# A change to a kernel

A Trainium2 kernel in raw Bass. Each change is traced through the code before it is run; then its result is given, and at the end why.

## The kernel

This version passes the check below. Parts that the changes do not touch are left out, as marked.

~~~python
from contextlib import ExitStack
import concourse.bass as bass
from concourse import mybir
F32 = mybir.dt.float32
F32R = mybir.dt.float32r
U32 = mybir.dt.uint32
ALU = mybir.AluOpType
ACT = mybir.ActivationFunctionType
AX = mybir.AxisListType
P = 128
TILES = 4
BLOCK = P * TILES
HALVES = 2
TAPS = 4
FP4 = 16
EPS = 1e-5
ROUND = 1.5 * 2.0 ** 22
EXPONENT = 0x7F800000
JUST_BELOW = 1.0 - 2.0 ** -24
SIXTH = 1.0 / 6.0
# ... lines 21 to 28 left out
    def __init__(self, sem, per, unit=1):
        self.sem, self.per, self.unit = sem, per, unit
        self.credit = per * unit
    def at(self, place, n=None):
        n = self.per - 1 if n is None else n
        return self.sem, place.count(self.per * self.unit, (self.per + n + 1) * self.unit)
# ... lines 35 to 44 left out
        self.before = list(self.per)
# ... lines 46 to 58 left out
        signal, ahead, n = self.read_by[self.order[b][i - 1]]
# ... lines 60 to 63 left out
def build(nc, u, in_proj_w, conv_w, conv_b, dt_bias, A_log, D_skip, x_norm_w, x_norm_b, rms_w,
          out_proj_w, w_gate, w_up, w_down, out):
    SEQS, LEN, DIM = u.shape
    INNER = out_proj_w.shape[1]
    HEADS = A_log.shape[0]
    FF = w_gate.shape[0]
    CONV = conv_w.shape[0]
    STATE = (CONV - INNER) // 2
    KT = DIM // P
    ZT = INNER // P
    XT = CONV // P
    assert LEN == HALVES * BLOCK and INNER == HEADS * P and HEADS == ZT and 2 * STATE == P
    MT = ZT + XT + 1
    DT0 = INNER + CONV
    FT = -(-FF // P)
    FR = FF - (FT - 1) * P
    FH = FF // 2
    WB = DIM // FP4
    HB = FF // FP4
    u_rows = u.rearrange("s (f t p) d -> s f p t d", p=P, t=TILES)
    out_rows = out.rearrange("s (f t p) d -> s f p t d", p=P, t=TILES)
    with ExitStack() as ctx:
        def sb(name, shape, dt=F32):
# ... lines 87 to 93 stand in the diff
        wdown_t = sb("wdown_t", [P, FT, DIM])
        wout_t = sb("wout_t", [P, ZT, DIM])
        ident = sb("ident", [P, P])
        upto = sb("upto", [P, P])
        after = sb("after", [P, P])
        ones = sb("ones", [P, P])
# ... lines 100 to 106 stand in the diff
        a_bc = sb("a_bc", [P, HEADS])
        dtb4 = sb("dtb4", [HEADS, 1])
        diag4 = sb("diag4", [HEADS, HEADS])
        dtb_bc = sb("dtb_bc", [P, HEADS])
        bias = sb("bias", [P, MT])
        bias_tap = sb("bias_tap", [P, XT])
        round_bias = sb("round_bias", [P, 1])
        nsq = sb("nsq", [P, MT + 2])
        u_in = sb("u_in", [P, 2, TILES, DIM])
        stats = sb("stats", [P, TILES, 6])
        mv = sb("mv", [P, TILES, 2])
        ve = sb("ve", [P, TILES])
        rstd1 = sb("rstd1", [P, TILES])
        ve2 = sb("ve2", [P, TILES])
        rstd2 = sb("rstd2", [P, TILES])
        rstd12 = sb("rstd12", [P, TILES])
        u2n = sb("u2n", [P, TILES, DIM])
        xv = sb("xv", [P, TILES * DIM])
        xn = xv[:, :].rearrange("p (t d) -> p t d", t=TILES)
        xe = sb("xe", [P, TILES * DIM])
        xs = sb("xs", [P, TILES * WB])
        xrs = sb("xrs", [P, TILES * WB])
        u2t = [sb("u2t_hi", [P, KT, BLOCK], F32R), sb("u2t_lo", [P, KT, BLOCK], F32R)]
        xqt = [sb("xqt_hi", [P, KT, BLOCK], F32R), sb("xqt_lo", [P, KT, BLOCK], F32R)]
        dtr = sb("dtr", [P, TILES * HEADS])
# ... lines 132 to 146 left out
        before = sb("before", [P, XT, TAPS - 1])
# ... lines 148 to 165 left out
        hs = sb("hs", [P, 2, HB])
        hrs = sb("hrs", [P, 2, HB])
        ht = sb("ht", [P, 2, FT, P])
        att_flat = att[:, :, :, :].rearrange("p a h i -> p (a h i)")
        xdt_flat = xdt[:, :, :, :].rearrange("p a h i -> p (a h i)")
# ... lines 171 to 177 stand in the diff
            jobs.append((name, turns[0]))
            turns.append(turns.pop(0))
        def ffn_jobs(t):
            for j in range(2):
                job("gate", t, j)
# ... lines 183 to 252 left out
        readers, reads = [], [0, 0]
# ... lines 254 to 259 left out
        def signal(name, per, unit=1):
            return Signal(sem(name), per, unit)
# ... lines 262 to 264 left out
        consts_done = sem("consts_done")
        norm_in = sem("norm_in")
        norm_root = sem("norm_root")
# ... lines 268 to 270 left out
        waited = sem("waited")
        moved = [sem("moved_by_dve"), sem("moved_by_act")]
        weight_hi = sem("weight_hi")
        loaded = signal("loaded", 1, 16)
        stored = signal("stored", 1, 16)
        c_moved = signal("c_moved", 1, 16)
        stats_done = signal("stats_done", TILES)
        mv_done = signal("mv_done", 1)
        var2_done = signal("var2_done", 1)
        rstd12_done = signal("rstd12_done", 1)
        xn_done = signal("xn_done", 1)
        xamax_done = signal("xamax_done", 1)
        xs_done = signal("xs_done", 1)
        xrs_done = signal("xrs_done", 1)
        xscale_done = signal("xscale_done", 1)
        xe_done = signal("xe_done", 1)
        xt_done = signal("xt_done", 3)
# ... lines 288 to 293 stand in the diff
        lost_done = signal("lost_done", 1)
        dt_rest_done = signal("dt_rest_done", 1)
        dt_done = signal("dt_done", 1)
        da_done = signal("da_done", 1)
        da_hi_done = signal("da_hi_done", 1)
        da_lo_done = signal("da_lo_done", 1)
        groups = [(0, 1), (2, 3, 4)]
        assert sum(len(group) for group in groups) == XT
        tap_done = signal("tap_done", XT * (TAPS - 1))
        h_done = signal("h_done", TILES * 2)
        hamax_done = signal("hamax_done", TILES)
        hs_done = signal("hs_done", TILES)
        hrs_done = signal("hrs_done", TILES)
# ... lines 307 to 318 left out
        xc_round = signal("xc_round", 1)
# ... lines 320 to 324 left out
        u2n_done = signal("u2n_done", 1)
# ... lines 326 to 336 left out
        rstd1_done = signal("rstd1_done", 1)
        rstd2_done = signal("rstd2_done", 1)
        xv_done = signal("xv_done", 1)
# ... lines 340 to 375 left out
        def tap_of(at, n, j):
            group = groups[n > groups[0][-1]]
            return tap_done.at(at, group[0] * (TAPS - 1) + len(group) * j + n - group[0])
# ... lines 379 to 381 left out
        def _(sp):
            for s in (loaded, stored, c_moved):
                sp.sem_inc(s.sem, s.credit)
            sp.dma_start(u_in[:, 0], u_rows[0, 0]).then_inc(loaded.sem, 16)
            sp.wait_ge(zeros_done, 1)
            sp.dma_start(raw_gate[:, 0:FT - 1], w_gate[0:(FT - 1) * P, :].rearrange("(m p) d -> p m d", p=P)).then_inc(weights_in, 16)
            sp.dma_start(raw_gate[0:FR, FT - 1], w_gate[(FT - 1) * P:FF, :]).then_inc(weights_in, 16)
            sp.dma_start(raw_up[:, 0:FT - 1], w_up[0:(FT - 1) * P, :].rearrange("(m p) d -> p m d", p=P)).then_inc(weights_in, 16)
            sp.dma_start(raw_up[0:FR, FT - 1], w_up[(FT - 1) * P:FF, :]).then_inc(weights_in, 16)
            sp.dma_start(raw_down, w_down.rearrange("(m p) d -> p m d", p=P)).then_inc(weights_in, 16)
# ... lines 392 to 397 stand in the diff
                    sp.wait_ge(*stored.at(at.plus(-1)))
                    sp.sem_inc(waited, 1)
                    src = u_rows[at.seq, 1] if h == 0 else u_rows[at.seq + 1, 0]
                    sp.dma_start(u_in[:, (h + 1) % 2], src).then_inc(loaded.sem, 16)
                sp.wait_ge(*xc_done.at(at, 0))
                sp.sem_inc(waited, 1)
                sp.wait_ge(*ce_done.at(at.plus(-1)))
                sp.sem_inc(waited, 1)
                sp.wait_ge(*bank.filled(at.plus(-1), "score", TILES - 1))
                sp.dma_start(ct[:, :], xc[STATE:P, XT - 1, :]).then_inc(c_moved.sem, 16)
                sp.wait_ge(*out_done.at(at))
                sp.sem_inc(waited, 1)
                sp.dma_start(out_rows[at.seq, h], u_in[:, h]).then_inc(stored.sem, 16)
            blocks(sp, body)
            sp.wait_ge(*stored.at(Place(SEQS - 1, 1)))
        @blk.tensor
        def _(pe):
            for b in range(8):
                pe.sem_inc(bank.filled_sem[b], bank.per[b])
            pe.wait_ge(consts_done, 4)
            pe.wait_ge(raw_ready, 3)
            for n, (srcs, width, rows, dst) in enumerate(moves):
                b, i = bank.setup[n]
                if n >= 8:
                    pe.wait_ge(moved[readers[n - 8][0]], readers[n - 8][1])
                for q, src in enumerate(srcs):
                    mm = nc.tensor.transpose(banks[b][0:rows, q * P:(q + 1) * P], src, ident[:, :])
                mm.then_inc(bank.filled_sem[b], 1)
            b, i = bank.setup[len(moves)]
            pe.wait_ge(raw_ready, 4)
            pe.wait_ge(moved[0], reads[0])
            pe.wait_ge(moved[1], reads[1])
            nc.tensor.matmul(banks[b][:, 0:HEADS], ones[0:HEADS, :], diag4[:, :], start=True, stop=True).then_inc(bank.filled_sem[b], 1)
            pe.wait_ge(moved[0], reads[0] + 1)
            def turn(at, name, source, ready):
                for k in range(KT):
                    pe.wait_ge(*ready.at(at))
                    pe.wait_ge(*bank.emptied(at.plus(-1), "next", name, k))
                    for t in range(TILES):
                        mm = nc.tensor.transpose(banks[bank.of("next", name, k)][:, t * P:(t + 1) * P],
                                                 source[:, t, k * P:(k + 1) * P], ident[:, :])
                    mm.then_inc(bank.filled_sem[bank.of("next", name, k)], 1)
            def thrice(w_hi, w_lo, x):
                return [(k, wt, part_) for k in range(KT) for wt, part_ in ((w_hi, x[0]), (w_lo, x[0]), (w_hi, x[1]))]
            def in_proj(at, b, emptied, col):
                pe.wait_ge(*emptied)
                for n, (k, wt, x) in enumerate(thrice(win_hi, win_lo, u2t)):
                    mm = nc.tensor.matmul(banks[b][:, :], wt[:, k, col:col + P], x[:, k, :],
                                          start=(n == 0), stop=(n == 3 * KT - 1))
                mm.then_inc(bank.filled_sem[b], 1)
            def ffn_up(at, t):
                for j in range(2):
                    for name, c0 in (("gate", j * FH), ("up", FF + j * FH)):
                        b = bank.of(name, t, j)
                        pe.wait_ge(*bank.emptied(at, name, t, j))
                        for n, (k, wt, x) in enumerate(thrice(wgu_hi, wgu_lo, xqt)):
                            mm = nc.tensor.matmul(banks[b][:, 0:FH], x[:, k, t * P:(t + 1) * P],
                                                  wt[:, k, c0:c0 + FH], start=(n == 0), stop=(n == 3 * KT - 1))
                        mm.then_inc(bank.filled_sem[b], 1)
            def x_early(at):
                for m in x_order[:early]:
                    in_proj(at, bank.of("next", "x", m), bank.emptied(at.plus(-1), "next", "x", m), (ZT + m) * P)
            def steps(at):
                b = bank.of("next", "dt")
# ... lines 462 to 471 stand in the diff
            turn(start, "q", xn, xq_done)
            x_early(start)
            def body(at, h, more):
                for m in x_order[early:]:
                    in_proj(at, bank.of("x", m), bank.emptied(at, "x", m), (ZT + m) * P)
# ... lines 477 to 488 left out
                pe.wait_ge(*xqt_done.at(at))
# ... lines 490 to 492 left out
                def scan_in(t):
# ... lines 494 to 497 left out
                    for m in range(ZT):
                        mm = nc.tensor.transpose(banks[b][:, m * P:(m + 1) * P], xc[:, m, cols], ident[:, :])
                    mm.then_inc(bank.filled_sem[b], 1)
# ... lines 501 to 506 left out
                def scan_out(t):
# ... lines 508 to 515 left out
                    for m in range(HEADS):
                        mm = nc.tensor.matmul(banks[b][:, m * P:(m + 1) * P], xdt[:, t % 2, m], att[:, t % 2, m],
                                              start=True, stop=first)
                        if not first:
                            mm = nc.tensor.matmul(banks[b][:, m * P:(m + 1) * P], state[:, t % 2, m], ce[:, t % 2, m],
                                                  start=False, stop=True)
                    mm.then_inc(bank.filled_sem[b], 1)
# ... lines 523 to 525 left out
                    for m in range(HEADS):
                        mm = nc.tensor.matmul(banks[b][0:STATE, m * P:(m + 1) * P], bw[:, t % 2, m], xdt[:, t % 2, m],
                                              start=True, stop=True)
                    mm.then_inc(bank.filled_sem[b], 1)
                def h_turn(t):
                    pe.wait_ge(*hq_done.at(at, t))
                    for part_, ks in ((0, range(0, 4)), (1, range(4, FT))):
                        b = bank.of("ht", t, part_)
                        pe.wait_ge(*bank.emptied(at, "ht", t, part_))
                        for q, k in enumerate(ks):
                            w = P if k < FT - 1 else FR
                            mm = nc.tensor.transpose(banks[b][0:w, q * P:(q + 1) * P],
                                                     hv[:, t % 2, k * P:k * P + w], ident[:, :])
                        mm.then_inc(bank.filled_sem[b], 1)
                def output(t):
# ... lines 541 to 553 left out
                    for m in range(ZT):
                        mm = nc.tensor.matmul(banks[b][:, 0:DIM], g[:, t % 2, m], wout_t[:, m, :],
                                              start=(m == 0), stop=(m == ZT - 1))
                    mm.then_inc(bank.filled_sem[b], 1)
                scan_in(0)
                for t in range(TILES):
# ... lines 560 to 566 left out
                    if t == TILES - 2 and more:
                        turn(at.plus(1), "u", u2n, u2n_done)
                    h_turn(t)
                if more:
                    steps(at.plus(1))
                    turn(at.plus(1), "q", xn, xq_done)
# ... lines 573 to 576 left out
        def _(act):
            for s in (xc_round, u2t_hi_done, xqt_hi_done, dte_done, dtl_done, halo_done, u2n_done, xraw_done, tap3_done, decay_done, carry_done, zs_done,
                      xc_done, xd_done, sg_done, hc_done, ht_done, gsq_done):
                act.sem_inc(s.sem, s.credit)
            for dst, src in ((xw_bc, x_norm_w), (xb_bc, x_norm_b), (rw_bc, rms_w), (d_bc[:, :], D_skip), (a_bc[:, :], A_log)):
                act.dma_start(dst, src.unsqueeze(0).broadcast_to((P, src.shape[0]))).then_inc(params_in, 16)
            act.dma_start(cw[:, :, :], conv_w.rearrange("(m p) j -> p m j", p=P)).then_inc(params_in, 16)
# ... lines 584 to 589 stand in the diff
                if len(dst) == 2 or readers[n][0] == 1:
                    act.wait_ge(*bank.setup_filled(n))
                    act.activation(dst[0], banks[bank.setup[n][0]][0:rows, 0:width],
                                   ACT.Copy).then_inc(weight_hi if len(dst) == 2 else moved[1], 1)
            def turned(at, name, dst, done, guard):
                for k in range(KT):
                    b = bank.of("next", name, k)
                    act.wait_ge(*bank.filled(at.plus(-1), "next", name, k))
# ... lines 598 to 618 stand in the diff
                act.wait_ge(*one_plus_done.at(at))
                act.activation(dtl[:, :], dtw[:, :], ACT.Ln).then_inc(dtl_done.sem, 1)
            def halo(at, h):
                act.wait_ge(*xraw_done.at(at.plus(-1)))
                act.wait_ge(*tap_done.at(at.plus(-1)))
                act.activation(xraw[:, :, 0:TAPS - 1], xraw[:, :, BLOCK:] if h else before[:, :, :],
                               ACT.Copy).then_inc(halo_done.sem, 1)
                act.wait_ge(*halo_done.at(at))
                act.sem_inc(waited, 1)
                act.wait_ge(*bank.filled(at.plus(-1), "score", TILES - 1))
                act.sem_inc(waited, 1)
                act.wait_ge(*c_moved.at(at.plus(-1)))
                act.sem_inc(waited, 1)
                act.wait_ge(*xd_done.at(at.plus(-1)))
                act.sem_inc(waited, 1)
            def convolved(at, ns):
                for n in ns:
                    m = x_order[n]
                    if n < early:
                        b = bank.of("next", "x", m)
                        act.wait_ge(*bank.filled(at.plus(-1), "next", "x", m))
                    else:
                        b = bank.of("x", m)
                        act.wait_ge(*bank.filled(at, "x", m))
                    act.activation(xraw[:, m, TAPS - 1:], banks[b][:, :], ACT.Identity,
# ... lines 644 to 652 stand in the diff
            halo(start, 0)
            convolved(start, range(early))
            def h_round(at, t):
                act.wait_ge(*he_done.at(at, t))
                act.activation(he[:, :], he[:, :], ACT.Relu, bias=round_bias[:, 0:1], scale=ROUND).then_inc(hc_done.sem, 1)
            def body(at, h, more):
# ... lines 659 to 671 left out
                for n, m in enumerate(x_order):
# ... lines 673 to 675 left out
                for m in range(ZT):
# ... lines 677 to 680 left out
                    act.activation(zs[:, m, :], banks[b][:, :], ACT.Silu, bias=bias[:, m:m + 1]).then_inc(zs_done.sem, 1)
                for m in range(ZT):
# ... lines 683 to 685 left out
                    act.activation(xd[:, m, :], xc[:, m, :], ACT.Copy, scale=d_bc[:, m:m + 1]).then_inc(xd_done.sem, 1)
# ... lines 687 to 694 left out
                for t in range(TILES):
                    if t < TILES - 1:
                        gates(at, t + 1)
                    if t == 0 and more:
                        act.wait_ge(*bank.filled(at.plus(-1), "next", "u", KT - 1))
# ... lines 700 to 706 left out
                    if t == TILES - 2 and more:
                        turned(at.plus(1), "u", u2t[0], u2t_hi_done, bank.filled(at, "z", ZT - 1))
                    for part_, k0, k1, rows in ((0, 0, 4, P), (1, 4, FT - 1, P), (1, FT - 1, FT, FR)):
# ... lines 710 to 715 left out
                        c0 = (k0 - 4 * part_) * P
                        ins = act.activation(ht[0:rows, t % 2, k0:k1].rearrange("p k i -> p (k i)"),
                                             banks[b][0:rows, c0:c0 + (k1 - k0) * P], ACT.Copy)
                        if k1 != FT - 1:
                            ins.then_inc(ht_done.sem, 1)
# ... lines 721 to 728 left out
        def _(pool):
            for s in (rstd1_done, rstd2_done, xv_done, xq_done, da_upto_done, att_done, ce_done,
                      kept_done, hq_done, hv_done, rg_done, g_done, gpair_done, gsum_done):
                pool.sem_inc(s.sem, s.credit)
            pool.memset(raw_in[:, MT - 1], 0.0)
# ... lines 734 to 740 stand in the diff
            pool.memset(round_bias[:, :], -ROUND)
            pool.memset(ones[:, :], 1.0).then_inc(consts_done, 1)
            pool.wait_ge(consts_done, 1)
            pool.affine_select(out=ident[:, :], in_=ident[:, :], compare_op=ALU.not_equal, fill=1.0, base=0,
                               pattern=[[-1, P]], channel_multiplier=1).then_inc(consts_done, 1)
            pool.affine_select(out=upto[:, :], in_=upto[:, :], compare_op=ALU.is_ge, fill=0.0, base=0,
# ... lines 747 to 754 stand in the diff
            def second_root(at):
                pool.wait_ge(*var2_done.at(at))
                pool.tensor_tensor(rstd2[:, :], ve2[:, :], minus_half[:, 0:TILES], ALU.pow).then_inc(rstd2_done.sem, 1)
            def spread(x, n):
                return x.unsqueeze(2).broadcast_to((P, n, FP4))
            def x_over_scale(at):
                pool.wait_ge(*xscale_done.at(at))
                pool.wait_ge(*u2n_done.at(at))
                pool.tensor_tensor(xv[:, :].rearrange("p (b e) -> p b e", e=FP4),
                                   xn.rearrange("p t (b e) -> p (t b) e", e=FP4),
                                   spread(xrs[:, :], TILES * WB), ALU.mult).then_inc(xv_done.sem, 1)
            def x_times_scale(at):
                pool.wait_ge(*xround_done.at(at))
                v = xv[:, :].rearrange("p (b e) -> p b e", e=FP4)
                pool.tensor_tensor(v, v, spread(xs[:, :], TILES * WB), ALU.mult).then_inc(xq_done.sem, 1)
            root(start)
            second_root(start)
            pool.wait_ge(*xscale_done.at(start))
            pool.wait_ge(*u2n_done.at(start))
            pool.tensor_tensor(xv[:, :].rearrange("p (b e) -> p b e", e=FP4),
                               xn.rearrange("p t (b e) -> p (t b) e", e=FP4),
                               spread(xrs[:, :], TILES * WB), ALU.mult).then_inc(xv_done.sem, 1)
            x_times_scale(start)
            def log_decays(at, tiles=range(TILES)):
                for t in tiles:
                    if t == 0:
                        pool.wait_ge(*da_lo_done.at(at))
                        pool.wait_ge(*bank.filled(at.plus(-1), "cum", TILES - 1))
                    for dst, src in zip(da_upto, (da_hi, da_lo)):
# ... lines 784 to 789 stand in the diff
                v = hv[:, t % 2].rearrange("p (b e) -> p b e", e=FP4)
                pool.tensor_tensor(v, v, spread(hrs[:, t % 2], HB), ALU.mult).then_inc(hv_done.sem, 1)
            def h_times_scale(at, t):
                pool.wait_ge(*hround_done.at(at, t))
                v = hv[:, t % 2].rearrange("p (b e) -> p b e", e=FP4)
                pool.tensor_tensor(v, v, spread(hs[:, t % 2], HB), ALU.mult).then_inc(hq_done.sem, 1)
            def rms_root(at, t):
                pool.wait_ge(*rq_done.at(at, t))
                pool.tensor_tensor(rg[:, t % 2:t % 2 + 1], rq[:, t % 2:t % 2 + 1], minus_half[:, 0:1],
                                   ALU.pow).then_inc(rg_done.sem, 1)
            def body(at, h, more):
# ... lines 801 to 809 left out
                def add_squares(t):
                    pool.wait_ge(*gsq_done.at(at, t))
                    pool.tensor_tensor(gsq[:, t % 2, 0:2], gsq[:, t % 2, 0:2], gsq[:, t % 2, 2:4], ALU.add).then_inc(gpair_done.sem, 1)
                    pool.wait_ge(*gpair_done.at(at, t))
                    pool.tensor_tensor(gsq[:, t % 2, 0], gsq[:, t % 2, 0], gsq[:, t % 2, 1], ALU.add).then_inc(gsum_done.sem, 1)
                for t in range(TILES):
# ... lines 816 to 832 left out
                    if h or t:
                        pool.wait_ge(*state_done.at(*((at, t - 1) if t else (at.plus(-1), TILES - 1))))
                        pool.tensor_tensor(kept[:, :, :], state[:, t % 2],
                                           carry[:, t, :, P - 1:P].broadcast_to((STATE, HEADS, P)),
                                           ALU.mult).then_inc(kept_done.sem, 1)
                    else:
                        pool.sem_inc(kept_done.sem, 1)
# ... lines 840 to 852 left out
                    log_decays(at.plus(1), (0, 1))
                rms_root(at, TILES - 1)
                if more:
                    log_decays(at.plus(1), (2, 3))
            blocks(pool, body)
# ... lines 858 to 864 stand in the diff
            chain = [0]
            def link(ins):
# ... lines 867 to 872 stand in the diff
            link(dve.tensor_reduce(nsq[:, 0:MT], scratch[:, 0:MT * DIM].rearrange("p (m d) -> p m d", m=MT), AX.X, ALU.add))
            link(dve.tensor_tensor(scratch[:, 0:2 * INNER], raw_out_flat, raw_out_flat, ALU.mult))
            dve.tensor_reduce(nsq[:, MT:MT + 2], scratch[:, 0:2 * INNER].rearrange("p (m d) -> p m d", m=2), AX.X,
                              ALU.add).then_inc(norm_in, 1)
            for raw in raw_q:
                width = raw.shape[1]
                nb = width // FP4
                q3 = raw.rearrange("p (b e) -> p b e", e=FP4)
                grain = scratch[:, 0:width]
                link(dve.tensor_reduce(wamax[:, 0:nb], q3, AX.X, ALU.max, apply_absolute_value=True))
                link(dve.tensor_scalar(wamax[:, 0:nb], wamax[:, 0:nb], SIXTH, 1e-12, ALU.mult, ALU.max))
                link(dve.reciprocal(wrs[:, 0:nb], wamax[:, 0:nb]))
                link(dve.tensor_scalar(wrs[:, 0:nb], wrs[:, 0:nb], JUST_BELOW, None, ALU.mult))
                link(dve.tensor_tensor(q3, q3, wrs[:, 0:nb].unsqueeze(2).broadcast_to((P, nb, FP4)), ALU.mult))
                link(dve.tensor_scalar(grain.bitcast(U32), raw.bitcast(U32), EXPONENT, None, ALU.bitwise_and))
                link(dve.tensor_scalar(grain, grain, 1.0, ROUND, ALU.max, ALU.mult))
                link(dve.tensor_tensor(raw, raw, grain, ALU.add))
                link(dve.tensor_tensor(raw, raw, grain, ALU.subtract))
                link(dve.tensor_tensor(q3, q3, wamax[:, 0:nb].unsqueeze(2).broadcast_to((P, nb, FP4)), ALU.mult))
            dve.sem_inc(raw_ready, 1)
            dve.wait_ge(norm_root, 1)
            dve.wait_ge(params_in, 8 * 16)
            link(dve.tensor_scalar(nsq[:, :], nsq[:, :], 1e-6, None, ALU.max))
            link(dve.reciprocal(nsq[:, :], nsq[:, :]))
            link(dve.tensor_scalar(nsq[:, 0:MT], nsq[:, 0:MT], float(DIM) ** -0.5, None, ALU.mult))
# ... lines 898 to 901 left out
            link(dve.tensor_tensor(raw_in, raw_in, xw_bc[:, :].unsqueeze(1).broadcast_to((P, MT, DIM)), ALU.mult))
            dve.sem_inc(raw_ready, 1)
            link(dve.tensor_tensor(raw_out, raw_out, nsq[:, MT:MT + 2].unsqueeze(2).broadcast_to((P, 2, INNER)), ALU.mult))
            link(dve.tensor_tensor(raw_out, raw_out, rw_bc[:, :].unsqueeze(1).broadcast_to((P, 2, INNER)), ALU.mult))
            dve.sem_inc(raw_ready, 1)
            link(dve.memset(before[:, :, :], 0.0))
            tap3 = cw[:, :, TAPS - 1]
            link(dve.tensor_tensor(bias_tap[:, :], bias[:, ZT:ZT + XT], tap3, ALU.mult))
            link(dve.tensor_tensor(bias_tap[:, :], bias_tap[:, :], cb[:, :], ALU.add))
            link(dve.tensor_tensor(dtb4[:, :], dtb4[:, :], bias[0:HEADS, MT - 1:MT], ALU.add))
            dve.wait_ge(consts_done, 4)
# ... lines 913 to 915 left out
            dve.sem_inc(raw_ready, 1)
# ... lines 917 to 919 left out
            for n, (srcs, width, rows, dst) in enumerate(moves):
                if readers[n][0] == 0:
                    dve.wait_ge(*bank.setup_filled(n))
                    psum = banks[bank.setup[n][0]][0:rows, 0:width]
                    if len(dst) == 2:
                        split += 1
                        dve.wait_ge(weight_hi, split)
# ... lines 927 to 984 stand in the diff
                        dve.wait_ge(*guard)
                    dve.wait_ge(*hi_done.at(at, k))
                    dve.tensor_tensor(dst[1][:, k], banks[bank.of("next", name, k)][:, :], dst[0][:, k].bitcast(F32),
                                      ALU.subtract).then_inc(done.sem, 1)
# ... lines 989 to 997 stand in the diff
            def steps_out(at):
                dve.wait_ge(*dte_done.at(at))
                dve.tensor_scalar(dtw[:, :], dte[:, :], 1.0, None, ALU.add).then_inc(one_plus_done.sem, 1)
                dve.wait_ge(*one_plus_done.at(at))
                dve.scalar_tensor_tensor(out=dtn[:, :], in0=dtw[:, :], scalar=-1.0, in1=dte[:, :], op0=ALU.add,
                                         op1=ALU.subtract).then_inc(lost_done.sem, 1)
                dve.wait_ge(*lost_done.at(at))
                dve.scalar_tensor_tensor(out=dtr[:, :], in0=dtr[:, :], scalar=0.0, in1=dtn[:, :], op0=ALU.max,
                                         op1=ALU.subtract).then_inc(dt_rest_done.sem, 1)
                dve.wait_ge(*dt_rest_done.at(at))
                dve.wait_ge(*dtl_done.at(at))
                dve.tensor_tensor(dts[:, :, :].rearrange("p t h -> p (t h)"), dtr[:, :], dtl[:, :],
                                  ALU.add).then_inc(dt_done.sem, 1)
                dve.wait_ge(*dt_done.at(at))
                dve.wait_ge(*da_upto_done.at(at.plus(-1)))
                dve.tensor_tensor(da[:, :, :], dts[:, :, :], a_bc[:, :].unsqueeze(1).broadcast_to((P, TILES, HEADS)),
                                  ALU.mult).then_inc(da_done.sem, 1)
                dve.wait_ge(*da_done.at(at))
                dve.tensor_copy(da_hi[:, :, :], da[:, :, :]).then_inc(da_hi_done.sem, 1)
                dve.wait_ge(*da_hi_done.at(at))
                dve.tensor_tensor(da_lo[:, :, :], da[:, :, :], da_hi[:, :, :].bitcast(F32),
                                  ALU.subtract).then_inc(da_lo_done.sem, 1)
            rest(start, "u", u2t, u2t_hi_done, u2t_done, None)
# ... lines 1021 to 1023 left out
            def other_taps(at, group):
                for j in range(TAPS - 1):
                    for n in group:
# ... lines 1027 to 1034 left out
                        dve.scalar_tensor_tensor(out=xc[:, m, :], in0=xraw[:, m, j:j + BLOCK], scalar=cw[:, m, j:j + 1],
                                                 in1=xc[:, m, :], op0=ALU.mult, op1=ALU.add).then_inc(tap_done.sem, 1)
            other_taps(start, groups[0])
            def h_make(at, t):
                for j in range(2):
# ... lines 1040 to 1047 left out
                    dve.tensor_tensor(hv[:, t % 2, j * FH:(j + 1) * FH], sg[:, j * FH:(j + 1) * FH], banks[b][:, 0:FH],
                                      ALU.mult).then_inc(h_done.sem, 1)
                dve.wait_ge(*h_done.at(at, 2 * t + 1))
                dve.tensor_reduce(hs[:, t % 2], hv[:, t % 2].rearrange("p (b e) -> p b e", e=FP4), AX.X, ALU.max,
                                  apply_absolute_value=True).then_inc(hamax_done.sem, 1)
                dve.wait_ge(*hamax_done.at(at, t))
                dve.tensor_scalar(hs[:, t % 2], hs[:, t % 2], SIXTH, 1e-12, ALU.mult, ALU.max).then_inc(hs_done.sem, 1)
                dve.wait_ge(*hs_done.at(at, t))
                dve.reciprocal(hrs[:, t % 2], hs[:, t % 2]).then_inc(hrs_done.sem, 1)
                dve.wait_ge(*hrs_done.at(at, t))
                dve.tensor_scalar(hrs[:, t % 2], hrs[:, t % 2], JUST_BELOW, None, ALU.mult).then_inc(hscale_done.sem, 1)
            def h_exponent(at, t):
                dve.wait_ge(*hv_done.at(at, t))
                dve.tensor_scalar(he[:, :].bitcast(U32), hv[:, t % 2].bitcast(U32), EXPONENT, None,
                                  ALU.bitwise_and).then_inc(he_done.sem, 1)
            def h_to_grid(at, t):
                dve.wait_ge(*hc_done.at(at, t))
                dve.scalar_tensor_tensor(out=hv[:, t % 2], in0=he[:, :], scalar=ROUND, in1=hv[:, t % 2], op0=ALU.add,
                                         op1=ALU.add).then_inc(htm_done.sem, 1)
                dve.wait_ge(*htm_done.at(at, t))
                dve.scalar_tensor_tensor(out=hv[:, t % 2], in0=he[:, :], scalar=ROUND, in1=hv[:, t % 2], op0=ALU.add,
                                         op1=ALU.subtract, reverse1=True).then_inc(hround_done.sem, 1)
            def body(at, h, more):
# ... lines 1071 to 1074 left out
                def scan_operands(t):
# ... lines 1076 to 1081 left out
                    dve.tensor_tensor(xdt[:, t % 2], banks[b][:, :].rearrange("p (h i) -> p h i", h=HEADS),
                                      dts[:, t].unsqueeze(2).broadcast_to((P, HEADS, P)), ALU.mult).then_inc(xdt_done.sem, 1)
# ... lines 1084 to 1087 left out
                    dve.tensor_tensor(bw[:, t % 2], banks[b2][:, 0:STATE].unsqueeze(1).broadcast_to((P, HEADS, STATE)),
                                      decay[:, t, :, P - 1:P].broadcast_to((P, HEADS, STATE)), ALU.mult).then_inc(bw_done.sem, 1)
# ... lines 1090 to 1098 left out
                for t in range(TILES):
# ... lines 1100 to 1122 left out
                    psum = banks[b][0:STATE, :].rearrange("p (h i) -> p h i", h=HEADS)
# ... lines 1124 to 1179 left out
~~~

## The check

Each version is built for the chip and then run in the instruction-level simulator with its race detector on. The run must end, and the outputs must be finite and agree with the reference within bounds. A version can fail by a data race, a semaphore race, a deadlock, NaN or inf, wrong values, a read of memory that it has not written, or a refusal by the build. The simulator fills memory that was never written with NaN and refuses most reads of bytes that still belong to an earlier tile.

## Change 1, to the kernel above

~~~diff
--- before.py
+++ after.py
@@ -87,7 +87,7 @@
             return ctx.enter_context(nc.sbuf_tensor(name, shape, dt))
         def sem(name):
             return ctx.enter_context(nc.semaphore(name))
-        win_hi = sb("win_hi", [P, KT, DT0 + HEADS], F32R)
+        win_hi = sb("win_hi", [P, KT, DT0 + 2 * HEADS], F32R)
         win_lo = sb("win_lo", [P, KT, DT0 + HEADS], F32R)
         wgu_hi = sb("wgu_hi", [P, KT, 2 * FF], F32R)
         wgu_lo = sb("wgu_lo", [P, KT, 2 * FF], F32R)
@@ -100,7 +100,6 @@
         after_r = sb("after_r", [P, P], F32R)
         ones_r = sb("ones_r", [P, P], F32R)
         minus_half = sb("minus_half", [P, 2 * TILES])
-        half = sb("half", [P, MT + 2])
         cw = sb("cw", [P, XT, TAPS])
         cb = sb("cb", [P, XT])
         d_bc = sb("d_bc", [P, HEADS])
@@ -171,7 +170,8 @@
         xw_bc, xb_bc, rw_bc = att_flat[:, 0:DIM], att_flat[:, DIM:2 * DIM], att_flat[:, 2 * DIM:2 * DIM + INNER]
         WBLOCKS = (2 * FT * DIM + 2 * FF) // FP4
         wamax, wrs = xdt_flat[:, 0:WBLOCKS], xdt_flat[:, WBLOCKS:2 * WBLOCKS]
-        assert 2 * DIM + INNER <= 2 * HEADS * P and 2 * WBLOCKS <= 2 * HEADS * P
+        half = xdt_flat[:, 2 * WBLOCKS:2 * WBLOCKS + MT + 2]
+        assert 2 * DIM + INNER <= 2 * HEADS * P and 2 * WBLOCKS + MT + 2 <= 2 * HEADS * P
         banks = [ctx.enter_context(nc.psum_tensor(f"bank{b}", [P, 512], F32)) for b in range(8)]
         jobs, turns = [], [0, 1, 2, 3, 4, 5, 6, 7]
         def job(*name):
@@ -288,6 +288,7 @@
         xround_done = signal("xround_done", 1)
         u2t_done = signal("u2t_done", KT)
         xqt_done = signal("xqt_done", KT)
+        dt_part_done = signal("dt_part_done", 1)
         dtr_done = signal("dtr_done", 1)
         minus_abs_done = signal("minus_abs_done", 1)
         one_plus_done = signal("one_plus_done", 1)
@@ -392,6 +393,8 @@
             sp.dma_start(raw_in[:, 0:MT - 1], in_proj_w[0:DT0, :].rearrange("(m p) d -> p m d", p=P)).then_inc(weights_in, 16)
             sp.dma_start(raw_in[0:HEADS, MT - 1], in_proj_w[DT0:DT0 + HEADS, :]).then_inc(weights_in, 16)
             sp.dma_start(raw_out, out_proj_w.rearrange("(m p) d -> p m d", p=P)).then_inc(weights_in, 16)
+            sp.wait_ge(*mv_done.at(start))
+            sp.sem_inc(waited, 1)
             def body(at, h, more):
                 if more:
                     nxt = at.plus(1)
@@ -462,10 +465,12 @@
                 pe.wait_ge(*u2t_done.at(at))
                 pe.wait_ge(*bank.emptied(at.plus(-1), "next", "dt"))
                 for t in range(TILES):
-                    for n, (k, wt, x) in enumerate(thrice(win_hi, win_lo, u2t)):
-                        mm = nc.tensor.matmul(banks[b][:, t * HEADS:(t + 1) * HEADS],
-                                              x[:, k, t * P:(t + 1) * P], wt[:, k, DT0:DT0 + HEADS],
-                                              start=(n == 0), stop=(n == 3 * KT - 1))
+                    c0 = 2 * t * HEADS
+                    for k in range(KT):
+                        nc.tensor.matmul(banks[b][:, c0:c0 + 2 * HEADS], u2t[0][:, k, t * P:(t + 1) * P],
+                                         win_hi[:, k, DT0:DT0 + 2 * HEADS], start=(k == 0), stop=False)
+                        mm = nc.tensor.matmul(banks[b][:, c0:c0 + HEADS], u2t[1][:, k, t * P:(t + 1) * P],
+                                              win_hi[:, k, DT0:DT0 + HEADS], start=False, stop=(k == KT - 1))
                 mm.then_inc(bank.filled_sem[b], 1)
             turn(start, "u", u2n, u2n_done)
             steps(start)
@@ -584,6 +589,18 @@
             act.dma_start(cb[:, :], conv_b.rearrange("(m p) -> p m", p=P),
                           allow_slow_non_contiguous=True).then_inc(params_in, 16)
             act.dma_start(dtb4[:, :], dt_bias.unsqueeze(1)).then_inc(params_in, 16)
+            def norm_again(at):
+                act.wait_ge(*rstd2_done.at(at))
+                act.wait_ge(*xn_done.at(at))
+                for t in range(TILES):
+                    ins = act.activation(u2n[:, t], xn[:, t], ACT.Copy, scale=rstd2[:, t:t + 1])
+                ins.then_inc(u2n_done.sem, 1)
+            def x_round(at):
+                act.wait_ge(*xe_done.at(at))
+                act.activation(xe[:, :], xe[:, :], ACT.Relu, bias=round_bias[:, 0:1], scale=ROUND).then_inc(xc_round.sem, 1)
+            act.wait_ge(consts_done, 4)
+            norm_again(start)
+            x_round(start)
             act.wait_ge(params_in, 8 * 16)
             act.activation(a_bc[:, :], a_bc[:, :], ACT.Exp).then_inc(a_exp, 1)
             for n, (srcs, width, rows, dst) in enumerate(moves):
@@ -598,21 +615,12 @@
                     if guard is not None:
                         act.wait_ge(*guard)
                     act.activation(dst[:, k, :], banks[b][:, :], ACT.Copy).then_inc(done.sem, 1)
-            def x_round(at):
-                act.wait_ge(*xe_done.at(at))
-                act.activation(xe[:, :], xe[:, :], ACT.Relu, bias=round_bias[:, 0:1], scale=ROUND).then_inc(xc_round.sem, 1)
             def gates(at, t):
                 for j in range(2):
                     b = bank.of("gate", t, j)
                     act.wait_ge(*bank.filled(at, "gate", t, j))
                     act.wait_ge(*(h_done.at(at, 2 * t - 2 + j) if t else h_done.at(at.plus(-1), 2 * TILES - 2 + j)))
                     act.activation(sg[:, j * FH:(j + 1) * FH], banks[b][:, 0:FH], ACT.Silu).then_inc(sg_done.sem, 1)
-            def norm_again(at):
-                act.wait_ge(*rstd2_done.at(at))
-                act.wait_ge(*xn_done.at(at))
-                for t in range(TILES):
-                    ins = act.activation(u2n[:, t], xn[:, t], ACT.Copy, scale=rstd2[:, t:t + 1])
-                ins.then_inc(u2n_done.sem, 1)
             def softplus(at):
                 act.wait_ge(*minus_abs_done.at(at))
                 act.activation(dte[:, :], dtn[:, :], ACT.Exp).then_inc(dte_done.sem, 1)
@@ -644,9 +652,6 @@
                                    bias=bias[:, ZT + m:ZT + m + 1]).then_inc(xraw_done.sem, 1)
                     act.activation(xc[:, m, :], banks[b][:, :], ACT.Identity, bias=bias_tap[:, m:m + 1],
                                    scale=cw[:, m, TAPS - 1:TAPS]).then_inc(tap3_done.sem, 1)
-            act.wait_ge(consts_done, 4)
-            norm_again(start)
-            x_round(start)
             turned(start, "u", u2t[0], u2t_hi_done, None)
             softplus(start)
             turned(start, "q", xqt[0], xqt_hi_done, None)
@@ -734,7 +739,7 @@
             pool.memset(raw_gate[:, FT - 1], 0.0)
             pool.memset(raw_up[:, FT - 1], 0.0).then_inc(zeros_done, 1)
             pool.memset(minus_half[:, :], -0.5)
-            pool.memset(half[:, :], 0.5)
+            pool.memset(half, 0.5)
             pool.memset(ident[:, :], 0.0)
             pool.memset(upto[:, :], 1.0)
             pool.memset(after[:, :], 1.0)
@@ -747,8 +752,6 @@
                                pattern=[[1, P]], channel_multiplier=-1).then_inc(consts_done, 1)
             pool.affine_select(out=after[:, :], in_=after[:, :], compare_op=ALU.is_ge, fill=0.0, base=-1,
                                pattern=[[-1, P]], channel_multiplier=1).then_inc(consts_done, 1)
-            pool.wait_ge(norm_in, 1)
-            pool.tensor_tensor(nsq[:, :], nsq[:, :], half[:, :], ALU.pow).then_inc(norm_root, 1)
             def root(at):
                 pool.wait_ge(*mv_done.at(at))
                 pool.tensor_tensor(rstd1[:, :], ve[:, :], minus_half[:, 0:TILES], ALU.pow).then_inc(rstd1_done.sem, 1)
@@ -784,6 +787,8 @@
                         ins = pool.tensor_tensor(dst[:, t], upto[:, :].unsqueeze(1).broadcast_to((P, HEADS, P)),
                                                  src[:, t].bitcast(F32).unsqueeze(2).broadcast_to((P, HEADS, P)), ALU.mult)
                     ins.then_inc(da_upto_done.sem, 1)
+            pool.wait_ge(norm_in, 1)
+            pool.tensor_tensor(nsq[:, :], nsq[:, :], half, ALU.pow).then_inc(norm_root, 1)
             log_decays(start)
             def h_over_scale(at, t):
                 pool.wait_ge(*hscale_done.at(at, t))
@@ -858,7 +863,7 @@
         @blk.vector
         def _(dve):
             for s in (stats_done, mv_done, var2_done, rstd12_done, xn_done, xamax_done, xs_done, xrs_done,
-                      xscale_done, xe_done, xt_done, xround_done, dtr_done, minus_abs_done, one_plus_done, lost_done, dt_rest_done, dt_done, da_done, da_hi_done, da_lo_done, tap_done, u2t_done, xqt_done, h_done, hamax_done, hs_done, hrs_done,
+                      xscale_done, xe_done, xt_done, xround_done, dt_part_done, dtr_done, minus_abs_done, one_plus_done, lost_done, dt_rest_done, dt_done, da_done, da_hi_done, da_lo_done, tap_done, u2t_done, xqt_done, h_done, hamax_done, hs_done, hrs_done,
                       hscale_done, he_done, htm_done, hround_done, xdt_done, scm_done, bw_done, rq_done, mix_done,
                       out_done, yd_done, state_done):
                 dve.sem_inc(s.sem, s.credit)
@@ -867,6 +872,55 @@
                 chain[0] += 1
                 ins.then_inc(setup_dve, 1)
                 dve.wait_ge(setup_dve, chain[0])
+            def norm_stats(at, h):
+                dve.wait_ge(*loaded.at(at))
+                for t in range(TILES):
+                    dve.bn_stats(stats[:, t], u_in[:, h, t]).then_inc(stats_done.sem, 1)
+                dve.wait_ge(*stats_done.at(at))
+                dve.sem_inc(waited, 1)
+                for t in range(TILES):
+                    mm = dve.bn_aggr(mv[:, t], stats[:, t])
+                mm.then_inc(rstd12_done.sem, 1)
+                dve.wait_ge(*rstd12_done.at(at, 0))
+                dve.tensor_scalar(ve[:, :], mv[:, :, 1], EPS, None, ALU.add).then_inc(mv_done.sem, 1)
+            def norm_second(at):
+                dve.wait_ge(*rstd1_done.at(at))
+                dve.tensor_tensor(ve2[:, :], mv[:, :, 1], rstd1[:, :], ALU.mult).then_inc(xt_done.sem, 1)
+                dve.wait_ge(*xt_done.at(at, 0))
+                dve.tensor_tensor(ve2[:, :], ve2[:, :], rstd1[:, :], ALU.mult).then_inc(xt_done.sem, 1)
+                dve.wait_ge(*xt_done.at(at, 1))
+                dve.tensor_scalar(ve2[:, :], ve2[:, :], EPS, None, ALU.add).then_inc(var2_done.sem, 1)
+            def norm_apply(at, h):
+                for t in range(TILES):
+                    ins = dve.tensor_scalar(xn[:, t], u_in[:, h, t], mv[:, t, 0:1], rstd1[:, t:t + 1], ALU.subtract, ALU.mult)
+                ins.then_inc(xn_done.sem, 1)
+            def x_scales(at):
+                dve.wait_ge(*xn_done.at(at))
+                dve.tensor_reduce(xs[:, :], xn.rearrange("p t (b e) -> p (t b) e", e=FP4), AX.X, ALU.max,
+                                  apply_absolute_value=True).then_inc(xamax_done.sem, 1)
+                dve.wait_ge(*xamax_done.at(at))
+                dve.tensor_scalar(xs[:, :], xs[:, :], SIXTH, 1e-12, ALU.mult, ALU.max).then_inc(xs_done.sem, 1)
+                dve.wait_ge(*xs_done.at(at))
+                dve.reciprocal(xrs[:, :], xs[:, :]).then_inc(xrs_done.sem, 1)
+                dve.wait_ge(*xrs_done.at(at))
+                dve.tensor_scalar(xrs[:, :], xrs[:, :], JUST_BELOW, None, ALU.mult).then_inc(xscale_done.sem, 1)
+            def x_exponent(at):
+                dve.wait_ge(*xv_done.at(at))
+                dve.tensor_scalar(xe[:, :].bitcast(U32), xv[:, :].bitcast(U32), EXPONENT, None,
+                                  ALU.bitwise_and).then_inc(xe_done.sem, 1)
+            def x_to_grid(at):
+                dve.wait_ge(*xc_round.at(at))
+                dve.scalar_tensor_tensor(out=xv[:, :], in0=xe[:, :], scalar=ROUND, in1=xv[:, :], op0=ALU.add,
+                                         op1=ALU.add).then_inc(xt_done.sem, 1)
+                dve.wait_ge(*xt_done.at(at, 2))
+                dve.scalar_tensor_tensor(out=xv[:, :], in0=xe[:, :], scalar=ROUND, in1=xv[:, :], op0=ALU.add,
+                                         op1=ALU.subtract, reverse1=True).then_inc(xround_done.sem, 1)
+            norm_stats(start, 0)
+            norm_second(start)
+            norm_apply(start, 0)
+            x_scales(start)
+            x_exponent(start)
+            x_to_grid(start)
             dve.wait_ge(weights_in, 8 * 16)
             link(dve.memset(nsq[:, 0:1], 0.0))
             link(dve.tensor_tensor(scratch[:, 0:MT * DIM], arena[:, a_in:a_out], arena[:, a_in:a_out], ALU.mult))
@@ -927,58 +981,12 @@
                         dve.tensor_tensor(dst[1], psum, dst[0].bitcast(F32), ALU.subtract).then_inc(moved[0], 1)
                     else:
                         dve.tensor_copy(dst[0], psum).then_inc(moved[0], 1)
+            for n in range(KT):
+                dve.wait_ge(moved[0], reads[0])
+                dve.tensor_copy(win_hi[:, n, DT0 + HEADS:DT0 + 2 * HEADS], win_lo[:, n, DT0:DT0 + HEADS])
             dve.wait_ge(*bank.setup_filled(len(moves)))
             b = bank.setup[len(moves)][0]
             dve.tensor_copy(dtb_bc[:, :], banks[b][:, 0:HEADS]).then_inc(moved[0], 1)
-            def norm_stats(at, h):
-                dve.wait_ge(*loaded.at(at))
-                for t in range(TILES):
-                    dve.bn_stats(stats[:, t], u_in[:, h, t]).then_inc(stats_done.sem, 1)
-                dve.wait_ge(*stats_done.at(at))
-                dve.sem_inc(waited, 1)
-                for t in range(TILES):
-                    mm = dve.bn_aggr(mv[:, t], stats[:, t])
-                mm.then_inc(rstd12_done.sem, 1)
-                dve.wait_ge(*rstd12_done.at(at, 0))
-                dve.tensor_scalar(ve[:, :], mv[:, :, 1], EPS, None, ALU.add).then_inc(mv_done.sem, 1)
-            def norm_second(at):
-                dve.wait_ge(*rstd1_done.at(at))
-                dve.tensor_tensor(ve2[:, :], mv[:, :, 1], rstd1[:, :], ALU.mult).then_inc(xt_done.sem, 1)
-                dve.wait_ge(*xt_done.at(at, 0))
-                dve.tensor_tensor(ve2[:, :], ve2[:, :], rstd1[:, :], ALU.mult).then_inc(xt_done.sem, 1)
-                dve.wait_ge(*xt_done.at(at, 1))
-                dve.tensor_scalar(ve2[:, :], ve2[:, :], EPS, None, ALU.add).then_inc(var2_done.sem, 1)
-            def norm_apply(at, h):
-                for t in range(TILES):
-                    ins = dve.tensor_scalar(xn[:, t], u_in[:, h, t], mv[:, t, 0:1], rstd1[:, t:t + 1], ALU.subtract, ALU.mult)
-                ins.then_inc(xn_done.sem, 1)
-            def x_scales(at):
-                dve.wait_ge(*xn_done.at(at))
-                dve.tensor_reduce(xs[:, :], xn.rearrange("p t (b e) -> p (t b) e", e=FP4), AX.X, ALU.max,
-                                  apply_absolute_value=True).then_inc(xamax_done.sem, 1)
-                dve.wait_ge(*xamax_done.at(at))
-                dve.tensor_scalar(xs[:, :], xs[:, :], SIXTH, 1e-12, ALU.mult, ALU.max).then_inc(xs_done.sem, 1)
-                dve.wait_ge(*xs_done.at(at))
-                dve.reciprocal(xrs[:, :], xs[:, :]).then_inc(xrs_done.sem, 1)
-                dve.wait_ge(*xrs_done.at(at))
-                dve.tensor_scalar(xrs[:, :], xrs[:, :], JUST_BELOW, None, ALU.mult).then_inc(xscale_done.sem, 1)
-            def x_exponent(at):
-                dve.wait_ge(*xv_done.at(at))
-                dve.tensor_scalar(xe[:, :].bitcast(U32), xv[:, :].bitcast(U32), EXPONENT, None,
-                                  ALU.bitwise_and).then_inc(xe_done.sem, 1)
-            def x_to_grid(at):
-                dve.wait_ge(*xc_round.at(at))
-                dve.scalar_tensor_tensor(out=xv[:, :], in0=xe[:, :], scalar=ROUND, in1=xv[:, :], op0=ALU.add,
-                                         op1=ALU.add).then_inc(xt_done.sem, 1)
-                dve.wait_ge(*xt_done.at(at, 2))
-                dve.scalar_tensor_tensor(out=xv[:, :], in0=xe[:, :], scalar=ROUND, in1=xv[:, :], op0=ALU.add,
-                                         op1=ALU.subtract, reverse1=True).then_inc(xround_done.sem, 1)
-            norm_stats(start, 0)
-            norm_second(start)
-            norm_apply(start, 0)
-            x_scales(start)
-            x_exponent(start)
-            x_to_grid(start)
             def rest(at, name, dst, hi_done, done, guard):
                 for k in range(KT):
                     if guard is not None:
@@ -989,9 +997,12 @@
             def steps_in(at):
                 b = bank.of("next", "dt")
                 dve.wait_ge(*bank.filled(at.plus(-1), "next", "dt"))
-                dve.tensor_tensor(dtr[:, :].rearrange("p (t h) -> p t h", t=TILES),
-                                  banks[b][:, 0:TILES * HEADS].rearrange("p (t h) -> p t h", t=TILES),
-                                  dtb_bc[:, :].unsqueeze(1).broadcast_to((P, TILES, HEADS)), ALU.add).then_inc(dtr_done.sem, 1)
+                psum = banks[b][:, 0:2 * TILES * HEADS].rearrange("p (t h) -> p t h", t=TILES)
+                dtr3 = dtr[:, :].rearrange("p (t h) -> p t h", t=TILES)
+                dve.tensor_tensor(dtr3, psum[:, :, 0:HEADS], dtb_bc[:, :].unsqueeze(1).broadcast_to((P, TILES, HEADS)),
+                                  ALU.add).then_inc(dt_part_done.sem, 1)
+                dve.wait_ge(*dt_part_done.at(at))
+                dve.tensor_tensor(dtr3, dtr3, psum[:, :, HEADS:2 * HEADS], ALU.add).then_inc(dtr_done.sem, 1)
                 dve.wait_ge(*dtr_done.at(at))
                 dve.scalar_tensor_tensor(out=dtn[:, :], in0=dtr[:, :], scalar=-1.0, in1=dtr[:, :], op0=ALU.mult,
                                          op1=ALU.min).then_inc(minus_abs_done.sem, 1)
~~~

### Trace

1. The hunks in order.
- `win_hi` gains HEADS columns.
- `half` stops being its own tensor and becomes a slice of `xdt_flat` behind `wamax` and `wrs`, with a new assert.
- Signal `dt_part_done` is added, and DVE credits it.
- SP gains a wait on `mv_done.at(start)` plus `sem_inc(waited, 1)`.
- `steps` on PE: two matmuls per k, 2*HEADS columns per t.
- ACT: `norm_again(start)` and `x_round(start)` move ahead of the `params_in` wait.
- Pool: `memset(half, 0.5)` goes to the new place; the `norm_in` wait and the pow move behind `x_times_scale(start)`.
- DVE: the norm helpers and their start calls move ahead of the `weights_in` wait; KT copies into `win_hi` are added; `steps_in` becomes two adds.

2. Sizes. The banks hold `m * P` columns for HEADS and ZT, and 512 is the width, so HEADS is at most 4. `groups` gives XT = 5; with HEADS = 4 and STATE = 64, CONV = 512 + 128 = 640, which agrees. `raw_out` is viewed as 2 row blocks, so DIM = 256 and KT = 2. MT = 4 + 5 + 1 = 10. DT0 = 1152. `win_hi` grows from 1156 to 1160 columns, and per k the new columns are 1156 to 1159.

3. Does `half` overlap anything? It needs 12 columns behind 2 * WBLOCKS, and the assert bounds that by 1024. FF is not printed; with 688, for instance, WBLOCKS is 278 and `half` sits at 556 to 567. `wamax` and `wrs` end where it starts, whatever FF is. The writer is Pool's memset, followed on Pool by the `ones` memset with `then_inc(consts_done, 1)` and `pool.wait_ge(consts_done, 1)`, so the later pow reads filled bytes. The next owner is `xdt`, first written by DVE in `scan_operands`, long after `dve.wait_ge(norm_root, 1)`, which the pow increments. The dtype holds as well: `att` receives parameters by ACT-issued DMA, where the Trainium skill on DMA allows no cast, and `xdt` pairs with `att` in a matmul. The slice is closed on both ends.

4. Does the moved setup form a cycle?
- DVE: `norm_stats` needs `loaded`, SP's first DMA, then increments `mv_done`.
- Pool: `root(start)` gives `rstd1_done`.
- DVE: `norm_second` gives `var2_done`, then `norm_apply` gives `xn_done`, then `x_scales` gives `xscale_done`, and DVE stops at `xv_done`.
- Pool: `second_root` gives `rstd2_done`.
- ACT: after `consts_done` 4, `norm_again` gives `u2n_done`, then ACT stops at `xe_done`.
- Pool: with `xscale_done` and `u2n_done` it writes `xv`.
- DVE: `x_exponent` gives `xe_done`; ACT: `xc_round`; DVE: `x_to_grid` gives `xround_done`; Pool: `x_times_scale`.

Only then does Pool wait on `norm_in`. DVE reaches it after `x_to_grid`, which needs nothing from Pool beyond `xv_done`. DVE then waits on `norm_root`, which Pool gives before `log_decays(start)`. No edge points back. Had the old Pool position been kept, Pool would have blocked `root(start)`; the diff moves it. SP's weight DMAs need only `zeros_done`, early on Pool.

5. Do the early results survive the weight preparation? `scratch[:, 0:MT * DIM]` is 2560 columns wide and `arena[:, a_in:a_out]` is of the same width, while `xv`, `xe` and `u2n` are separate `sb` tensors of 4 * 256 = 1024 columns. A view of one of these cannot be that wide. `u_in` was loaded at the start before the change too. So the weight work cannot overwrite `xv` or `u2n` through those names.

6. Constants for the early work: `minus_half` and `round_bias` are memset on Pool ahead of `ones`. Pool passes `consts_done` 1 and ACT passes `consts_done` 4 before using them. Pool's `xv` overwrites `xn` in place while ACT and DVE read it: `u2n_done` covers ACT, `xscale_done` covers DVE's reduce.

7. SP's new wait. `mv_done` has credit 1, so the wait at start is for 2 and is met by the start increment. The following increment needs the next `loaded`, whose DMA SP issues only after this wait. It also means DVE has passed its own `loaded` wait of 32 before another DMA can raise that semaphore. SP has issued every weight DMA by then, so none of them is held up.

8. The copies. `dve.wait_ge(moved[0], reads[0])` stands before each `tensor_copy(win_hi[:, n, 1156:1160], win_lo[:, n, 1152:1156])`, n = 0 and 1. DVE's own subtracts into `win_lo` increment `moved[0]`, so the read after write has a completion wait. The copies carry no increment. Can PE read early? PE waits for `reads[0] + 1`, met by the `dtb_bc` copy that follows them on DVE. The Trainium skill calls that queue strict FIFO and says a next op does not normally start until the pipe empties, while warning that this does not make same-engine reads safe. Here the reader is PE, waiting on the completion of a later DVE op, and on `u2t_done` later still. ACT's high parts go to `win_hi`, for which the moves list is left out; columns past 1155 were absent from its old shape.

9. `steps`, KT = 2, c0 = 0, 8, 16, 24; the last ends at column 32 of one bank. For t = 0, k = 0: `start=True` overwrites columns 0 to 7 with u_hi times [w_hi | w_lo]. The second matmul, `start=False`, adds u_lo times w_hi to columns 0 to 3, whose bits are set. k = 1 adds to 0 to 7 and then to 0 to 3. For t = 1 the start clears the bank's bits, as the Trainium skill on PSUM states, but not its data, and t = 0 is finished. At t = 3 columns 24 to 31 behave alike. Columns c0 + 4 to c0 + 7 never see `stop=True` themselves; the same page measures that flag as having no effect, and the last matmul in the bank carries it. The three products equal those of `thrice`.

10. `steps_in`. The view of 32 columns as 4 groups of 8 matches c0. The first add takes columns 0 to 3 plus `dtb_bc`; after `dt_part_done` the second adds 4 to 7 into `dtr`. Each has one PSUM input, within the one-input limit. `dtr_done` now rides on the second read, so a bank release tied to it covers both; the release table is left out. `dt_part_done` has its credit in DVE's list, one increment per place, and DVE alone waits on it.

11. Space is 32 bytes more for `win_hi` against a removed 48-byte `half`. The riskiest access is PE's read of `win_hi` columns 1156 to 1159, closed by `pe.wait_ge(moved[0], reads[0] + 1)`; next is the open-ended stop in `steps`. No fault stands on the printed lines, so the expectation is that the version passes.

Verdict before the run: it passes the check (chance of passing: 85 in 100).

### Result

The version passed the check.

## Why change 1 passed

A near version failed with a semaphore race:

~~~text
SemaphoreRace: SP (I-82) increments semaphore 121:loaded from 32 to 48 and is not ordered after DVE (I-3694)'s wait for it >= 32, which can be met by SP (I-55) (incremented it to 32) and also by this update: on hardware the wait may pass after either.
~~~

From that version to this one:

~~~diff
--- before.py
+++ after.py
@@ -394,4 +394,6 @@
             sp.dma_start(raw_in[0:HEADS, MT - 1], in_proj_w[DT0:DT0 + HEADS, :]).then_inc(weights_in, 16)
             sp.dma_start(raw_out, out_proj_w.rearrange("(m p) d -> p m d", p=P)).then_inc(weights_in, 16)
+            sp.wait_ge(*mv_done.at(start))
+            sp.sem_inc(waited, 1)
             def body(at, h, more):
                 if more:
~~~

The easiest break is on semaphore `loaded`. SP first credits it with 16. The first `u_in` load brings it to 32, the value that DVE's moved `norm_stats(start, 0)` awaits. In the first trip SP's next load is gated only by `stored.at(at.plus(-1))`, which the initial credit of 16 already meets, so nothing there ties it to DVE.

`sp.wait_ge(*mv_done.at(start))` closes this. `mv_done` starts at 1 and the wait is for 2; only DVE's `tensor_scalar(ve...)` at start can supply that, and it comes after DVE's `loaded` wait.

The near version lacks just this wait and the `sem_inc` behind it. Its message names SP's load raising `loaded` from 32 to 48, not ordered after DVE's wait for 32. The rule behind the message: an update that a wait did not count, but that could also meet it, must be ordered after the wait or after the increments that the wait counted. The Trainium skill on DMA gives the chip-side reason: two DMAs in flight on one semaphore can fill a count together.

Before the change SP had no such wait. DVE reached `norm_stats` only after `dve.wait_ge(weights_in, 8 * 16)`, on DMAs that SP issued after the first load. That alone orders SP's next load after neither DVE's wait nor the first load's increment; no run shown isolates what the checker took as ordering.

The trace in hindsight. Step 7 decided it: it computes the waits of 2 and 32 and says DVE passes `loaded` before another DMA can raise it. Step 11 nevertheless ranks other accesses as riskiest. The dtype of `xdt` in step 3 is inferred, its declaration being left out; FF in step 3 is an example; step 8 lacks the moves list and step 10 the bank release table. The pass settles, for the simulator, the early setup order of step 4, the `half` slice, the `win_hi` copies and the open stop of step 9. It settles none of them on the chip.

To carry over. When a consumer's first wait on a DMA semaphore moves ahead of setup waits, check that the issuer's next increment of that semaphore is ordered after the wait or after the increments that the wait counts; a wait met by an initial credit orders nothing.
